# A change to a kernel

A Trainium2 kernel in raw Bass. Each change is traced through the code before it is run; then its result is given, and at the end why.

## The inputs

From the reference program:

~~~python
kernel_name = 'mk_gnn_resnorm_d2_gnn_r8_6c278c'
~~~

The reference program's inputs, by name, type and shape:

~~~text
x: float32 [6250, 512]
src: int32 [106250]
dst: int32 [106250]
L0_gnn_W1: float32 [512, 512]
L0_gnn_b1: float32 [512]
L0_gnn_W2: float32 [512, 512]
L0_gnn_b2: float32 [512]
L1_gnn_W_l: float32 [512, 512]
L1_gnn_b_l: float32 [512]
L1_gnn_W_r: float32 [512, 512]
~~~

## The kernel

This version passes the check below. Parts that the changes do not touch are left out, as marked.

~~~python
from contextlib import ExitStack
import concourse.bass as bass
from concourse import mybir
P = 128
D = 512
KD = D // P
CHUNKS = 4
GROUP = CHUNKS * P
SLOTS = 8
BODY = SLOTS * CHUNKS
SPLIT = 4
STAGE = 8
NEXTS = 2
COUNT = 16
LAG = 2
PE_LAG = 2
SUMS = 2
PAIRED = 3
HI_BANKS = 2
MINE = 4
RES = 4
EPS = 1e-5
SELF_LOOP_W = 2.0
def gnn_program(nc, n_nodes, x, src, dst, dst_groups, w1, b1, w2, b2, wl, bl, wr, out):
    fp32 = mybir.dt.float32
    fp32r = mybir.dt.float32r
    bf16 = mybir.dt.bfloat16
    i32 = mybir.dt.int32
    ALU = mybir.AluOpType
    ACT = mybir.ActivationFunctionType
    AX = mybir.AxisListType
    TILES = -(-n_nodes // P)
    ROWS = TILES * P
    GROUPS = dst_groups.shape[0]
    BODIES = GROUPS // SLOTS
    COLS = GROUPS * CHUNKS
    HALVES = -(-GROUPS // P)
    GROWS = GROUPS // HALVES
    LAST = TILES - 1
    NUMBERS = 3 * GROUPS + 1
    assert n_nodes % P and GROUPS > SLOTS
    assert GROWS * HALVES == GROUPS and BODIES * SLOTS == GROUPS and TILES >= 6
    table = [nc.dram_tensor(f"table{n}", (ROWS, D), fp32, kind="Internal").ap() for n in range(3)]
    raw_dram = nc.dram_tensor("raw_ranges", (2, GROUPS), i32, kind="Internal").ap()
    range_dram = nc.dram_tensor("ranges_dram", (1, NUMBERS), i32, kind="Internal").ap()
    ctx = ExitStack()
    with ctx:
        def sb(name, shape, dt):
            return ctx.enter_context(nc.sbuf_tensor(name, shape, dt))
        def pb(name, shape, dt=fp32):
            return ctx.enter_context(nc.psum_tensor(name, shape, dt))
        def sem(name):
            return ctx.enter_context(nc.semaphore(name))
        mine = sb("mine", [P, MINE, D], fp32)
        stage = sb("stage", [P, STAGE, D], fp32)
        rows = sb("rows", [P, SLOTS, CHUNKS * D], fp32)
        part_hi = sb("part_hi", [P, SPLIT, PAIRED * D], fp32r)
        part_lo = sb("part_lo", [P, SPLIT, PAIRED * D], fp32r)
        onehot = sb("onehot", [P, SPLIT, PAIRED, P], fp32r)
        onehot_next = sb("onehot_next", [P, NEXTS, PAIRED, P], fp32r)
        whole_hot = sb("whole_hot", [P, SPLIT, CHUNKS - PAIRED, P], fp32)
        whole_hot_next = sb("whole_hot_next", [P, NEXTS, CHUNKS - PAIRED, P], fp32)
        weight_a = sb("weight_a", [P, KD, D], fp32)
        weight_b = sb("weight_b", [P, KD, D], fp32)
        bias = sb("bias", [P, D], fp32)
        ones = sb("ones", [1, P], fp32)
        agg_sb = sb("agg_sb", [P, D], fp32)
        aggT = sb("aggT", [P, D], fp32)
        pair = sb("pair", [P, 2, D], fp32)
        z = sb("z", [P, RES, D], fp32)
        dst_rel = sb("dst_rel", [P, COLS], fp32)
        src_slot = sb("src_slot", [P, SLOTS, CHUNKS], i32)
        window = sb("window", [P, 2 * P], bf16)
        ident = sb("ident", [P, P], fp32)
        twice = sb("twice", [P, P], fp32)
        zeros = sb("zeros", [P, P], bf16)
        span = sb("span", [P, 1], fp32)
        degree = sb("degree", [P, TILES], fp32)
        dinv = sb("dinv", [P, TILES], fp32)
        rmean = sb("rmean", [P, TILES], fp32)
        share = sb("share", [P, TILES], fp32)
        stats = sb("stats", [P, 6], fp32)
        moment = sb("moment", [P, 2], fp32)
# ... lines 84 to 89 left out
        ranges = sb("ranges", [1, NUMBERS], i32)
        rows_flat = rows[:, :, :].rearrange("p s f -> p (s f)")
        at = [0]
        def early(width, dt, size=4):
            a = at[0]
            at[0] = a + -(-width * size // 4)
            v = rows_flat[:, a:at[0]]
            return v if dt == fp32 else v.bitcast(dt)
# ... lines 98 to 127 left out
        consts_made = sem("consts_made")
# ... lines 129 to 144 left out
        hots_counted = sem("hots_counted")
        counted = sem("counted")
        degree_made = sem("degree_made")
        root_made = sem("root_made")
        x_loaded = [sem(f"x_loaded{n}") for n in range(11)]
        scaled = sem("scaled")
        rel_made = sem("rel_made")
        weights_loaded = [sem(f"weights_loaded{n}") for n in range(3)]
        own_weights_made = sem("own_weights_made")
        bias_loaded = [sem(f"bias_loaded{n}") for n in range(3)]
        table_stored = [sem(f"table_stored{n}") for n in range(4)]
        src_loaded = [sem(f"src_loaded{s}") for s in range(SLOTS)]
        gathered = [sem(f"gathered{s}") for s in range(SLOTS)]
        hi_made = sem("hi_made")
        hi_ps_made = sem("hi_ps_made")
        lo_made = sem("lo_made")
        onehot_made = sem("onehot_made")
        split_free = sem("split_free")
        agg_done = [sem(f"agg_done{n}") for n in range(3)]
# ... lines 164 to 168 left out
        aggT_made = [sem(f"aggT_made{n}") for n in range(3)]
        prod_done = [sem(f"prod_done{n}") for n in range(3)]
        prod_free = [sem(f"prod_free{n}") for n in range(3)]
        pair_loaded = sem("pair_loaded")
# ... lines 173 to 179 left out
        def passes_of(eng):
            return eng.value_load(ranges[0:1, NUMBERS - 1:NUMBERS], min_val=1, max_val=TILES)
        def stand_alone(eng):
            eng.sem_inc(passed, 1)
        def as_tile(eng, value):
            tile = eng.alloc_register(f"tile{len(tiles)}")
            tiles.append(tile)
            eng.reg_mov(tile, value)
            return eng.snap(tile, min_val=0, max_val=LAST)
        def lo_of(eng, g, r):
            return as_tile(eng, eng.value_load(ranges[0:1, bass.ds(g, 1)], min_val=0, max_val=LAST) + r)
        def hi_of(eng, g, r):
            return as_tile(eng, eng.value_load(ranges[0:1, bass.ds(GROUPS + g, 1)], min_val=0, max_val=LAST) + r)
        def ahead(eng, t, k):
            return as_tile(eng, t + k)
        def back(eng, t, k):
            if isinstance(t, int):
                return t - k
            tile = eng.alloc_register(f"tile{len(tiles)}")
            tiles.append(tile)
            eng.reg_alu(tile, eng.snap(t - k), 0, ALU.max)
            return eng.snap(tile, min_val=0, max_val=LAST)
# ... lines 202 to 214 left out
        def hot_of(paired, whole, q, c):
            return paired[:, q, c, :] if c < PAIRED else whole[:, q, c - PAIRED, :]
        def compare(eng, to, width, digit, at_chunk, op):
            return eng.tensor_tensor(
                to[:, :, :],
                window[:, 0:width].rearrange("p (o n) -> p o n", o=1).to_broadcast([P, COUNT, width]),
                digit[:, bass.ds(at_chunk, COUNT)].rearrange("p (c o) -> p c o", o=1).to_broadcast([P, COUNT, width]),
                op)
        def load_piece(eng, n):
            a, b, place, _ = pieces[n]
            eng.dma_start(place, x[a * P:b * P, :].rearrange("(t p) f -> p t f", p=P)).then_inc(x_loaded[n], 16)
        block = ctx.enter_context(nc.Block())
        @block.sync
        def _(sp):
            sp.dma_start(dst_g[0:GROWS], dst_groups.rearrange("(a p) e -> p a e", p=GROWS)).then_inc(group_rows_loaded, 16)
            sp.dma_start(dst_c, dst).then_inc(edges_loaded, 16)
            for s in range(SLOTS):
                sp.dma_start(src_slot[:, s, :], src[:, s * CHUNKS:(s + 1) * CHUNKS]).then_inc(src_loaded[s], 16)
            sp.wait_ge(raw_made, 1)
            sp.dma_start(raw_dram.rearrange("m (a p) -> p m a", p=GROWS), range_i[0:GROWS],
                         allow_slow_non_contiguous=True).then_inc(raw_stored, 16)
            sp.wait_ge(raw_stored, 16)
            sp.dma_start(raw_i, raw_dram.rearrange("m (o g) -> o (m g)", o=1)).then_inc(raw_loaded, 16)
            sp.wait_ge(masked_made, 1)
            sp.dma_start(range_dram, masked_i).then_inc(masked_stored, 16)
            sp.wait_ge(masked_stored, 16)
            sp.dma_start(ranges[:, :], range_dram).then_inc(ranges_loaded, 16)
            sp.dma_start(lo_raw[:, 0:GROUPS], range_dram[0:1, 0:GROUPS].to_broadcast([P, GROUPS]))\
              .then_inc(lo_loaded, 16)
            sp.dma_start(lo_raw[:, GROUPS:GROUPS + 1], range_dram[0:1, NUMBERS - 1:NUMBERS].to_broadcast([P, 1]))\
              .then_inc(lo_loaded, 16)
            for n, (_, _, _, late) in enumerate(pieces):
                if not late:
                    load_piece(sp, n)
            sp.wait_ge(counted, 1)
            sp.wait_ge(rel_made, 1)
            sp.dma_start(bias[0:1, :], b1).then_inc(bias_loaded[0], 16)
            for n, (_, _, _, late) in enumerate(pieces):
                if late:
                    load_piece(sp, n)
            sp.wait_ge(table_stored[0], 16 * len(pieces))
            sp.dma_start(weight_a[:, :, :], w1.rearrange("(k p) n -> p k n", p=P)).then_inc(weights_loaded[0], 16)
            sp.dma_start(weight_b[:, :, :], w2.rearrange("(k p) n -> p k n", p=P)).then_inc(weights_loaded[1], 16)
            sp.wait_ge(ranges_loaded, 16)
            passes = passes_of(sp)
            for layer in range(3):
                if layer == 1:
                    sp.wait_ge(prod_done[0], TILES)
                    sp.dma_start(bias[0:1, :], b2).then_inc(bias_loaded[1], 16)
                    sp.dma_start(weight_a[:, :, :], wl.rearrange("(k p) n -> p k n", p=P))\
                      .then_inc(weights_loaded[2], 16)
                if layer == 2:
                    sp.wait_ge(prod_done[1], TILES)
                    sp.dma_start(bias[:, :], bl.to_broadcast([P, D])).then_inc(bias_loaded[2], 16)
                    sp.dma_start(weight_b[:, :, :], wr.rearrange("(k p) n -> p k n", p=P))\
                      .then_inc(weights_loaded[2], 16)
                base = sp.snap(passes * (layer * BODIES))
                with sp.Fori(0, passes) as r:
                    with sp.Fori(0, BODIES) as i:
                        n = sp.snap(base + r * BODIES + i + 1)
                        for s in range(SLOTS):
                            sp.wait_ge(gathered[s], n * (16 * CHUNKS))
                            sp.dma_start(src_slot[:, s, :], src[:, bass.ds(i * BODY + BODY + s * CHUNKS, CHUNKS)])\
                              .then_inc(src_loaded[s], 16)
            for s in range(SLOTS):
                sp.wait_ge(src_loaded[s], sp.snap(passes * (3 * BODIES * 16) + 16))
            stand_alone(sp)
        @block.gpsimd
        def _(pool):
            pool.iota(window[:, :], pattern=[[1, 2 * P]], base=0, channel_multiplier=0,
                      allow_small_or_imprecise_dtypes=True).then_inc(consts_made, 1)
            pool.memset(zeros[:, :], 0.0).then_inc(consts_made, 1)
            pool.memset(eps[:, :], EPS).then_inc(consts_made, 1)
            pool.memset(unit[:, :], 1.0).then_inc(consts_made, 1)
            pool.memset(ones[:, :], 1.0).then_inc(consts_made, 1)
            pool.memset(ident[:, :], 0.0).then_inc(consts_made, 1)
            pool.memset(twice[:, :], 0.0).then_inc(consts_made, 1)
            pool.wait_ge(consts_made, 7)
            for m, v in ((ident, 1.0), (twice, SELF_LOOP_W)):
                pool.affine_select(out=m[:, :], in_=m[:, :], compare_op=ALU.not_equal, fill=v, base=0,
                                   pattern=[[-1, P]], channel_multiplier=1).then_inc(consts_made, 1)
            pool.wait_ge(digits_made, 1)
            with pool.Fori(0, COLS // (2 * COUNT)) as i:
                for s in range(2):
                    pool.wait_ge(hots_counted, i * 2 + (s + 1))
                    stand_alone(pool)
                    compare(pool, offset[s], TILES, tile_of, (i * 2 + s) * COUNT, ALU.subtract).then_inc(offset_made, 1)
            pool.wait_ge(ranges_loaded, 16)
            passes = passes_of(pool)
            for layer in range(3):
                pool.wait_ge(table_stored[layer], 16 * (len(pieces) if layer == 0 else TILES + RES))
                base = pool.snap(passes * (layer * BODIES))
                with pool.Fori(0, passes) as r:
                    with pool.Fori(0, BODIES) as i:
                        n = pool.snap(base + r * BODIES + i)
                        for s in range(SLOTS):
                            pool.wait_ge(src_loaded[s], n * 16 + 16)
                            pool.wait_ge(split_free, n * SLOTS + (s + 1))
                            stand_alone(pool)
                            for c in range(CHUNKS):
                                pool.indirect_dma_start(
                                    rows[:, s, c * D:(c + 1) * D], None, table[layer],
                                    bass.IndirectOffsetOnAxis(ap=src_slot[:, s, c:c + 1], axis=0))\
                                    .then_inc(gathered[s], 16)
        @block.scalar
        def _(act):
            act.wait_ge(consts_made, 9)
            with act.Fori(0, COLS // (2 * COUNT)) as i:
                for s in range(2):
                    act.wait_ge(offset_made, i * 2 + (s + 1))
                    act.activation(offset[s], offset[s], ACT.Square).then_inc(squared, 1)
                    act.wait_ge(squared, i * 2 + (s + 1))
                    act.activation(tile_hot[s], offset[s], ACT.Relu, bias=unit[:, 0:1], scale=-1.0)\
                       .then_inc(tile_hot_made, 1)
            act.wait_ge(degree_made, 1)
            act.activation(degree[:, :], degree[:, :], ACT.Sqrt).then_inc(root_made, 1)
# ... lines 331 to 337 left out
            for layer in range(3):
                normed = layer > 0
                def take_sums(t):
                    act.wait_ge(turned[layer], t + 1)
                    if layer == 2:
                        act.wait_ge(mine_loaded[layer], t * 16 + 16)
                        act.activation(pair[:, 0, :], mine[:, bass.ds(t % MINE, 1), :], ACT.Copy).then_inc(own_taken, 1)
                    act.wait_ge(agg_done[layer], t + 1)
                    act.activation(agg_sb[:, :], agg_ps[:, bass.ds(t % SUMS, 1), :], ACT.Identity,
                                   scale=scale_of[layer][:, bass.ds(t, 1)]).then_inc(agg_taken[layer], 1)
                def take_turned(k):
                    act.wait_ge(turned[layer], k + 2)
                    if layer == 2:
                        act.activation(pair[:, 1, :], turn2_ps[:, :], ACT.Copy)
                    act.activation(aggT[:, :], turn_ps[:, :], ACT.Copy).then_inc(aggT_made[layer], 1)
                def relu_first(k):
                    act.wait_ge(prod_done[layer], k + 1)
                    act.wait_ge(table_stored[layer + 1], k * 16 + 16)
                    act.activation(z[:, bass.ds(k % RES, 1), :], prod_ps[:, bass.ds(k % 2, 1), :], ACT.Relu,
                                   scale=dinv[:, bass.ds(k, 1)]).then_inc(prod_free[layer], 1)
                def take_root(k):
                    act.wait_ge(stats_made[layer], k + 1)
                    slot = bass.ds(k % RES, 1)
                    act.activation(std[:, slot], moments[:, slot, 1:2], ACT.Sqrt,
                                   bias=eps[:, 0:1]).then_inc(std_made[layer], 1)
                def normalise(k):
                    act.wait_ge(factors_made[layer], k + 1)
                    zk = z[:, bass.ds(k % RES, 1), :]
                    act.activation(zk, zk, ACT.Identity, bias=mean_term[:, bass.ds(k % RES, 1)],
                                   scale=rstd[:, bass.ds(k % RES, 1)]).then_inc(own_made[layer], 1)
                def load_x(k):
                    act.wait_ge(prod_free[layer], k + 1)
                    act.dma_start(pair[:, bass.ds(k % 2, 1), :], x[bass.ds(k * P, P), :]).then_inc(pair_loaded, 16)
                def load_mine(k):
                    act.wait_ge(mine_loaded[layer], k * 16)
                    if layer == 2:
                        act.wait_ge(own_taken, k + 1)
                    act.dma_start(mine[:, bass.ds(k % MINE, 1), :], table[layer][bass.ds(k * P, P), :])\
                       .then_inc(mine_loaded[layer], 16)
                def store(k, last=False):
                    if normed:
                        act.wait_ge(own_made[layer], k + 1)
                    else:
                        act.wait_ge(prod_free[layer], k + 3)
                    if not last:
                        act.wait_ge(table_stored[layer + 1], k * 16 + 16 * RES)
                    act.dma_start(stored_to[layer][bass.ds(k * P, P), :], z[:, bass.ds(k % RES, 1), :])\
                       .then_inc(table_stored[layer + 1], 16)
# ... lines 386 to 409 left out
                        act.nop()
                    else:
                        with act.If(t > 2):
                            store(back(act, t, 3))
                        act.nop()
                        with act.If(t > 1):
                            relu_first(back(act, t, 2))
                        act.nop()
                if layer == 1:
                    act.dma_start(pair[:, 0, :], x[0:P, :]).then_inc(pair_loaded, 16)
                act.wait_ge(table_stored[layer], 16 * (len(pieces) if layer == 0 else TILES + RES))
                act.dma_start(mine[:, 0, :], table[layer][0:P, :]).then_inc(mine_loaded[layer], 16)
                act.wait_ge(mine_loaded[layer], 16)
                act.dma_start(mine[:, 1, :], table[layer][P:2 * P, :]).then_inc(mine_loaded[layer], 16)
                act.reg_mov(seen, 0)
                base = act.snap(passes * (layer * BODIES * SLOTS))
                before = [act.alloc_register(f"act_before{layer}_{s}") for s in range(LAG)]
                for s in range(LAG):
                    act.reg_mov(before[s], 0)
                with act.Fori(0, passes) as r:
                    with act.Fori(0, BODIES) as i:
                        n = act.snap(base + (r * BODIES + i) * SLOTS)
                        m = act.snap((passes * (layer * BODIES) + r * BODIES + i + 1) * (16 * CHUNKS))
                        pieces_done = act.snap(n * PAIRED)
                        for s in range(SLOTS):
                            act.wait_ge(split_free, n + (s + 1 + SLOTS - SPLIT))
                            act.wait_ge(gathered[s], m)
                            for c in range(PAIRED):
                                if c == HI_BANKS:
                                    act.activation(part_hi[:, s % SPLIT, :], rows[:, s, 0:PAIRED * D],
                                                   ACT.Copy).then_inc(hi_made, 1)
                                act.wait_ge(lo_made, pieces_done + (s * PAIRED + c + 1))
                                act.activation(hi_ps[:, (s * PAIRED + c) % HI_BANKS, :], rows[:, s, c * D:(c + 1) * D],
                                               ACT.Copy).then_inc(hi_ps_made, 1)
                            done = act.snap(before[s % LAG], min_val=0, max_val=LAST)
                            first = act.snap(seen, min_val=0, max_val=LAST)
                            with act.If(done > first):
                                with act.Fori(first, done) as t:
                                    step(as_tile(act, t))
                                act.reg_mov(seen, done)
                            act.reg_mov(before[s % LAG], hi_of(act, i * SLOTS + s, r))
                first = act.snap(seen, min_val=0, max_val=LAST)
                with act.If(first < LAST):
                    with act.Fori(first, LAST) as t:
# ... lines 454 to 476 left out
                else:
# ... lines 478 to 480 left out
                    for k in range(t - 2, t):
                        store(k, last=True)
                        relu_first(k + 1)
                    store(t, last=True)
            act.wait_ge(table_stored[3], 16 * (TILES + RES))
        @block.vector
        def _(dve):
            chain = [0]
            def link(ins):
                chain[0] += 1
                ins.then_inc(dve_chain, 1)
                dve.wait_ge(dve_chain, chain[0])
            dve.wait_ge(group_rows_loaded, 16)
            link(dve.tensor_reduce(group_range[0:GROWS, 0, :], dst_g[0:GROWS], AX.X, ALU.min))
            link(dve.tensor_reduce(group_range[0:GROWS, 1, :], dst_g[0:GROWS], AX.X, ALU.max))
            dve.tensor_scalar(range_i[0:GROWS], group_range[0:GROWS], 7, None, ALU.arith_shift_right)\
               .then_inc(raw_made, 1)
            dve.wait_ge(edges_loaded, 16)
            link(dve.tensor_scalar(dst_bits, dst_c, P - 1, None, ALU.bitwise_and))
            link(dve.tensor_copy(node_in_tile, dst_bits))
            link(dve.tensor_scalar(dst_bits, dst_c, 7, None, ALU.arith_shift_right))
            dve.tensor_copy(tile_of, dst_bits).then_inc(digits_made, 1)
            dve.tensor_copy(dst_rel[:, :], dst_c).then_inc(digits_made, 1)
            dve.wait_ge(consts_made, 9)
            dve.wait_ge(digits_made, 2)
            def hots(begin, end):
                with dve.Fori(begin, end) as i:
                    for s in range(2):
                        dve.wait_ge(hots_counted, i * 2 + (s + 1))
                        compare(dve, node_hot[s], P, node_in_tile, (i * 2 + s) * COUNT, ALU.is_equal)\
                            .then_inc(node_hot_made, 1)
            hots(0, 2)
            dve.wait_ge(raw_loaded, 16)
            link(dve.tensor_copy(raw_f, raw_i))
            lo_f, hi_f = raw_f[:, 0:GROUPS], raw_f[:, GROUPS:2 * GROUPS]
            link(dve.tensor_tensor(steps_f, hi_f, lo_f, ALU.subtract))
            link(dve.tensor_reduce(worst, steps_f, AX.X, ALU.max))
            link(dve.tensor_tensor(steps_g[:, 0:GROUPS - 1], hi_f[:, 0:GROUPS - 1], lo_f[:, 1:GROUPS], ALU.subtract))
            link(dve.tensor_reduce(worst2, steps_g[:, 0:GROUPS - 1], AX.X, ALU.max))
            link(dve.tensor_scalar(worst, worst, 1.0, None, ALU.subtract))
            link(dve.tensor_tensor(worst, worst, worst2, ALU.max))
            link(dve.tensor_reduce(worst2, steps_g[:, 0:GROUPS - 1], AX.X, ALU.min))
# ... lines 523 to 525 left out
            link(dve.tensor_tensor(steps_f[:, 0:GROUPS - reach], hi_f[:, reach:GROUPS], hi_f[:, 0:GROUPS - reach],
                                   ALU.subtract))
            link(dve.tensor_reduce(worst2, steps_f[:, 0:GROUPS - reach], AX.X, ALU.max))
            link(dve.tensor_tensor(worst2, worst2, hi_f[:, reach - 1:reach], ALU.max))
            link(dve.tensor_scalar(worst2, worst2, float(SUMS - 1), None, ALU.subtract))
            link(dve.tensor_tensor(worst, worst, worst2, ALU.max))
            link(dve.tensor_tensor(worst, worst, lo_f[:, 0:1], ALU.max))
            link(dve.tensor_scalar(keep, worst, 1.0, None, ALU.is_lt))
            link(dve.tensor_scalar(masked_f[:, 0:2 * GROUPS], raw_f, keep, None, ALU.mult))
            link(dve.scalar_tensor_tensor(out=masked_f[:, 2 * GROUPS:3 * GROUPS], in0=masked_f[:, GROUPS:2 * GROUPS],
                                          scalar=3.0, in1=masked_f[:, 0:GROUPS], op0=ALU.mult, op1=ALU.subtract))
            link(dve.tensor_scalar(masked_f[:, 3 * GROUPS:NUMBERS], keep, -float(TILES - 1), float(TILES),
                                   ALU.mult, ALU.add))
            dve.tensor_copy(masked_i, masked_f).then_inc(masked_made, 1)
            hots(2, COLS // (2 * COUNT))
            dve.wait_ge(counted, 1)
            link(dve.tensor_copy(rmean[:, :], count_ps))
            dve.tensor_scalar(degree[:, :], rmean[:, :], SELF_LOOP_W, None, ALU.add).then_inc(degree_made, 1)
            link(dve.tensor_scalar(dinv[:, :], rmean[:, :], 1.0, None, ALU.max))
            link(dve.tensor_copy(share[:, :], rmean[:, :]))
            link(dve.reciprocal(rmean[:, :], dinv[:, :]))
            link(dve.tensor_tensor(share[:, :], share[:, :], rmean[:, :], ALU.mult))
            dve.wait_ge(lo_loaded, 32)
            link(dve.tensor_copy(lo_all, lo_raw))
            link(dve.tensor_scalar(lo_all, lo_all, float(P), None, ALU.mult))
            rel = dst_rel[:, :].rearrange("p (g c) -> p g c", c=CHUNKS)
            link(dve.tensor_tensor(rel, rel, lo_all[:, 0:GROUPS].rearrange("p (g o) -> p g o", o=1)
                                   .to_broadcast([P, GROUPS, CHUNKS]), ALU.subtract))
            dve.sem_inc(rel_made, 1)
            dve.tensor_copy(span[:, :], lo_all[:, GROUPS:GROUPS + 1])
            dve.wait_ge(root_made, 1)
            link(dve.reciprocal(dinv[:, :], degree[:, :]))
            for n, (a, b, place, _) in enumerate(pieces):
                dve.wait_ge(x_loaded[n], 16)
                for t in range(a, b):
                    last = dve.tensor_scalar(place[:, t - a, :], place[:, t - a, :], dinv[:, t:t + 1], None, ALU.mult)
                last.then_inc(scaled, 1)
            dve.wait_ge(ranges_loaded, 16)
            passes = passes_of(dve)
            seen = dve.alloc_register("dve_seen")
            links = dve.alloc_register("dve_links")
            meets_two = dve.alloc_register("dve_meets_two")
# ... lines 568 to 573 left out
            for layer in range(3):
                def marked(ins):
                    ins.then_inc(linked, 1)
                    v = dve.snap(dve.snap(links) + 1)
                    dve.reg_mov(links, v)
                    return v
                def until(v):
                    dve.wait_ge(linked, v)
                    stand_alone(dve)
                def chained(ins):
                    until(marked(ins))
                def take_stats(k, f=None):
                    dve.wait_ge(prod_done[layer], k + 1)
                    dve.wait_ge(table_stored[layer + 1], k * 16 + 16)
                    slot = bass.ds(k % RES, 1)
# ... lines 589 to 609 left out
                def make_reciprocal(f):
                    dve.wait_ge(std_made[layer], f + 1)
                    slot = bass.ds(f % RES, 1)
                    return marked(dve.reciprocal(rstd[:, slot], std[:, slot]))
                def make_mean_term(f, made):
                    slot = bass.ds(f % RES, 1)
                    until(made)
                    dve.scalar_tensor_tensor(out=mean_term[:, slot], in0=moments[:, slot, 0:1], scalar=-1.0,
                                             in1=rstd[:, slot].rearrange("p (o m) -> p o m", o=1),
                                             op0=ALU.mult, op1=ALU.mult).then_inc(factors_made[layer], 1)
                def make_factors(f):
                    make_mean_term(f, make_reciprocal(f))
                def step(t):
                    with dve.If(t > 2):
                        take_stats(back(dve, t, 2), back(dve, t, 3))
                    with dve.Else():
                        with dve.If(t > 1):
                            take_stats(back(dve, t, 2))
                        dve.nop()
                if layer == 2:
                    dve.wait_ge(weights_loaded[2], 32)
                    for j in range(KD):
                        block_j = weight_b[:, j, j * P:(j + 1) * P]
                        dve.tensor_tensor(block_j, block_j, ident[:, :], ALU.add).then_inc(own_weights_made, 1)
                    dve.wait_ge(bias_loaded[2], 16)
                dve.reg_mov(seen, 0)
                before = [dve.alloc_register(f"dve_before{layer}_{s}") for s in range(LAG)]
                for s in range(LAG):
                    dve.reg_mov(before[s], 0)
                base = dve.snap(passes * (layer * BODIES * SLOTS))
                with dve.Fori(0, passes) as r:
                    with dve.Fori(0, BODIES) as i:
                        n = dve.snap(base + (r * BODIES + i) * SLOTS)
                        pieces_done = dve.snap(n * PAIRED)
                        for s in range(SLOTS):
                            dve.wait_ge(split_free, n + (s + 1 + SLOTS - SPLIT))
                            for c in range(CHUNKS):
                                made = dve.tensor_scalar(hot_of(onehot, whole_hot, s % SPLIT, c), window[:, 0:P],
                                                         dst_rel[:, bass.ds(i * BODY + (s * CHUNKS + c), 1)], None,
                                                         ALU.is_equal)
                            made.then_inc(onehot_made, 1)
                            for c in range(PAIRED):
                                dve.wait_ge(hi_ps_made, pieces_done + (s * PAIRED + c + 1))
                                dve.tensor_tensor(part_lo[:, s % SPLIT, c * D:(c + 1) * D], rows[:, s, c * D:(c + 1) * D],
                                                  hi_ps[:, (s * PAIRED + c) % HI_BANKS, :],
                                                  ALU.subtract).then_inc(lo_made, 1)
                            code = dve.value_load(ranges[0:1, bass.ds(2 * GROUPS + i * SLOTS + s, 1)], min_val=0,
                                                  max_val=2 * LAST + 1)
# ... lines 658 to 676 left out
                    dve.wait_ge(onehot_made, dve.snap(base + r * GROUPS + GROUPS))
                    chained(dve.tensor_scalar(dst_rel[:, :], dst_rel[:, :], float(P), None, ALU.subtract))
                chained(dve.tensor_scalar(dst_rel[:, :], dst_rel[:, :], span[:, :], None, ALU.add))
                if layer == 0:
                    continue
                first = dve.snap(seen, min_val=0, max_val=LAST)
                with dve.If(first < LAST):
                    with dve.Fori(first, LAST) as t:
                        step(as_tile(dve, t))
                dve.nop()
                for k in range(LAST - 2, LAST + 1):
                    take_stats(k, k - 1)
                make_factors(LAST)
        @block.tensor
        def _(pe):
            pe.wait_ge(consts_made, 9)
            wide_zeros = zeros[:, :].rearrange("p (o n) -> p o n", o=1).to_broadcast([P, KD, P])
            pe.sem_inc(hots_counted, 2)
            pe.sem_inc(lo_made, HI_BANKS)
            pe.sem_inc(split_free, SLOTS)
            pe.sem_inc(own_taken, MINE)
            for layer in range(3):
                pe.sem_inc(turned[layer], 1)
                pe.sem_inc(agg_taken[layer], SUMS - 1)
                pe.sem_inc(prod_free[layer], 2)
                pe.sem_inc(table_stored[layer + 1], 16 * RES)
            pe.matmul(count_ps, zeros[:, :], zeros[:, 0:TILES], start=True, stop=False)
            with pe.Fori(0, COLS // (2 * COUNT)) as i:
                for s in range(2):
                    pe.wait_ge(node_hot_made, i * 2 + (s + 1))
                    pe.wait_ge(tile_hot_made, i * 2 + (s + 1))
                    for c in range(COUNT):
                        last = pe.matmul(count_ps, node_hot[s][:, c, :], tile_hot[s][:, c, :], start=False, stop=False)
                    last.then_inc(hots_counted, 1)
            pe.matmul(count_ps, zeros[:, :], zeros[:, 0:TILES], start=False, stop=True).then_inc(counted, 1)
            pe.wait_ge(ranges_loaded, 16)
            passes = passes_of(pe)
            cur = pe.alloc_register("pe_cur")
            seen = pe.alloc_register("pe_seen")
            met_two = pe.alloc_register("pe_met_two")
            pe.reg_mov(met_two, 0)
            for layer in range(3):
                weight = [weight_a, weight_b, weight_a][layer]
                def multiply(k):
                    pe.wait_ge(aggT_made[layer], k + 1)
                    pe.wait_ge(prod_free[layer], k + 1)
                    to = prod_ps[:, bass.ds(k % 2, 1), :]
                    if layer < 2:
                        pe.matmul(to, ones[:, :], bias[0:1, :], start=True, stop=False)
                    for j in range(KD):
                        last = pe.matmul(to, aggT[:, j * P:(j + 1) * P], weight[:, j, :], start=(layer == 2 and j == 0),
                                         stop=(layer < 2 and j == KD - 1))
                    if layer == 2:
                        for j in range(KD):
                            last = pe.matmul(to, pair[:, 1, j * P:(j + 1) * P], weight_b[:, j, :], start=False,
                                             stop=(j == KD - 1))
                    last.then_inc(prod_done[layer], 1)
                def turn(k):
                    pe.wait_ge(agg_taken[layer], k + SUMS)
                    if layer == 2:
                        pe.wait_ge(own_taken, k + (1 + MINE))
                        for j in range(KD):
                            pe.transpose(turn2_ps[:, j * P:(j + 1) * P], pair[:, 0, j * P:(j + 1) * P], ident[:, :])
                    for j in range(KD):
                        last = pe.transpose(turn_ps[:, j * P:(j + 1) * P], agg_sb[:, j * P:(j + 1) * P], ident[:, :])
                    last.then_inc(turned[layer], 1)
                def close(t):
                    to = agg_ps[:, bass.ds(t % SUMS, 1), :]
                    if layer < 2:
                        pe.wait_ge(mine_loaded[layer], t * 16 + 16)
                        last = pe.matmul(to, twice[:, :], mine[:, bass.ds(t % MINE, 1), :], start=False, stop=True)
                    else:
                        last = pe.matmul(to, zeros[:, :], wide_zeros, start=False, stop=True)
                    last.then_inc(agg_done[layer], 1)
                def open_next(t):
                    if not isinstance(t, int):
                        pe.wait_ge(agg_taken[layer], t + 1)
                    bank = (t + 1) % SUMS
                    pe.matmul(agg_ps[:, bass.ds(bank, 1), :], zeros[:, :], wide_zeros, start=True, stop=False)
                def finish(t):
                    close(t)
                    open_next(t)
                def step(t):
                    with pe.If(t > 0):
                        multiply(back(pe, t, 1))
                    pe.nop()
                    turn(t)
                def add_chunks(t, s, paired, whole, h, chunks):
                    to = agg_ps[:, bass.ds(t % SUMS, 1), :]
                    q = s % SPLIT
                    for c in chunks:
                        hot = hot_of(paired, whole, h, c)
                        if c < PAIRED:
                            pe.matmul(to, hot, part_hi[:, q, c * D:(c + 1) * D], start=False, stop=False)
                            last = pe.matmul(to, hot, part_lo[:, q, c * D:(c + 1) * D], start=False, stop=False)
                        else:
                            last = pe.matmul(to, hot, rows[:, s, c * D:(c + 1) * D], start=False, stop=False)
                    return last
                if layer < 2:
                    pe.wait_ge(weights_loaded[layer], 16)
                    pe.wait_ge(bias_loaded[layer], 16)
                else:
                    pe.wait_ge(own_weights_made, KD)
                open_next(-1)
                pe.reg_mov(cur, 0)
                pe.reg_mov(seen, 0)
                before = [pe.alloc_register(f"pe_before{layer}_{s}") for s in range(PE_LAG)]
                for s in range(PE_LAG):
                    pe.reg_mov(before[s], 0)
                base = pe.snap(passes * (layer * BODIES * SLOTS))
                with pe.Fori(0, passes) as r:
                    with pe.Fori(0, BODIES) as i:
                        n = pe.snap(base + (r * BODIES + i) * SLOTS)
                        pieces_done = pe.snap(n * PAIRED)
                        for s in range(SLOTS):
                            lo = lo_of(pe, i * SLOTS + s, r)
# ... lines 793 to 798 left out
                            pe.wait_ge(onehot_made, n + (s + 1))
                            pe.wait_ge(hi_made, n + (s + 1))
                            pe.wait_ge(lo_made, pieces_done + ((s + 1) * PAIRED + HI_BANKS))
                            add_chunks(lo, s, onehot, whole_hot, s % SPLIT, range(CHUNKS - 1))
                            with pe.If(hi > lo):
                                add_chunks(lo, s, onehot, whole_hot, s % SPLIT, range(CHUNKS - 1, CHUNKS))
# ... lines 805 to 808 left out
                                last = add_chunks(hi, s, onehot_next, whole_hot_next, s % NEXTS, range(CHUNKS))
                                last.then_inc(split_free, 1)
                            with pe.Else():
                                add_chunks(lo, s, onehot, whole_hot, s % SPLIT, range(CHUNKS - 1, CHUNKS)).then_inc(split_free, 1)
                            pe.reg_mov(cur, hi)
                            done = pe.snap(before[s % PE_LAG], min_val=0, max_val=LAST)
# ... lines 815 to 829 left out
def kernel(x, src, dst, L0_gnn_W1, L0_gnn_b1, L0_gnn_W2, L0_gnn_b2, L1_gnn_W_l, L1_gnn_b_l, L1_gnn_W_r):
# ... lines 831 to 857 left out
    args = [nc.dram_tensor(k, v.shape, mybir.dt.from_np(v.dtype), kind="ExternalInput").ap() for k, v in arrays.items()]
    out = nc.dram_tensor("y_rows", (tiles * P, D), mybir.dt.float32, kind="ExternalOutput").ap()
# ... lines 860 to 863 left out
~~~

## The check

Each version is built for the chip and then run in the instruction-level simulator with its race detector on. The run must end, and the outputs must be finite and agree with the reference within bounds. A version can fail by a data race, a semaphore race, a deadlock, NaN or inf, wrong values, a read of memory that it has not written, or a refusal by the build. The simulator fills memory that was never written with NaN and refuses most reads of bytes that still belong to an earlier tile.

## Change 1, to the kernel above

~~~diff
--- before.py
+++ after.py
@@ -15,7 +15,8 @@
 LAG = 2
 PE_LAG = 2
 SUMS = 2
-PAIRED = 3
+PAIRED = 2
+LOW_ROW = 32
 HI_BANKS = 2
 MINE = 4
 RES = 4
@@ -62,8 +63,11 @@
         whole_hot_next = sb("whole_hot_next", [P, NEXTS, CHUNKS - PAIRED, P], fp32)
         weight_a = sb("weight_a", [P, KD, D], fp32)
         weight_b = sb("weight_b", [P, KD, D], fp32)
+        weight_l = stage[:, 0:KD, :]
+        weight_r = stage[:, KD:2 * KD, :]
         bias = sb("bias", [P, D], fp32)
-        ones = sb("ones", [1, P], fp32)
+        ones = sb("ones", [LOW_ROW + 1, P], fp32r)
+        bias_pair = sb("bias_pair", [LOW_ROW + 1, 2, D], fp32r)
         agg_sb = sb("agg_sb", [P, D], fp32)
         aggT = sb("aggT", [P, D], fp32)
         pair = sb("pair", [P, 2, D], fp32)
@@ -151,7 +155,9 @@
         rel_made = sem("rel_made")
         weights_loaded = [sem(f"weights_loaded{n}") for n in range(3)]
         own_weights_made = sem("own_weights_made")
-        bias_loaded = [sem(f"bias_loaded{n}") for n in range(3)]
+        bias_rows_loaded = sem("bias_rows_loaded")
+        bias_loaded = sem("bias_loaded")
+        bias_pair_made = sem("bias_pair_made")
         table_stored = [sem(f"table_stored{n}") for n in range(4)]
         src_loaded = [sem(f"src_loaded{s}") for s in range(SLOTS)]
         gathered = [sem(f"gathered{s}") for s in range(SLOTS)]
@@ -248,26 +254,21 @@
                     load_piece(sp, n)
             sp.wait_ge(counted, 1)
             sp.wait_ge(rel_made, 1)
-            sp.dma_start(bias[0:1, :], b1).then_inc(bias_loaded[0], 16)
+            sp.dma_start(bias[:, :], bl.to_broadcast([P, D])).then_inc(bias_loaded, 16)
+            for row in (0, LOW_ROW):
+                sp.dma_start(pair[row:row + 1, 0, :], b1).then_inc(bias_rows_loaded, 16)
+                sp.dma_start(pair[row:row + 1, 1, :], b2).then_inc(bias_rows_loaded, 16)
             for n, (_, _, _, late) in enumerate(pieces):
                 if late:
                     load_piece(sp, n)
             sp.wait_ge(table_stored[0], 16 * len(pieces))
             sp.dma_start(weight_a[:, :, :], w1.rearrange("(k p) n -> p k n", p=P)).then_inc(weights_loaded[0], 16)
             sp.dma_start(weight_b[:, :, :], w2.rearrange("(k p) n -> p k n", p=P)).then_inc(weights_loaded[1], 16)
+            sp.dma_start(weight_l, wl.rearrange("(k p) n -> p k n", p=P)).then_inc(weights_loaded[2], 16)
+            sp.dma_start(weight_r, wr.rearrange("(k p) n -> p k n", p=P)).then_inc(weights_loaded[2], 16)
             sp.wait_ge(ranges_loaded, 16)
             passes = passes_of(sp)
             for layer in range(3):
-                if layer == 1:
-                    sp.wait_ge(prod_done[0], TILES)
-                    sp.dma_start(bias[0:1, :], b2).then_inc(bias_loaded[1], 16)
-                    sp.dma_start(weight_a[:, :, :], wl.rearrange("(k p) n -> p k n", p=P))\
-                      .then_inc(weights_loaded[2], 16)
-                if layer == 2:
-                    sp.wait_ge(prod_done[1], TILES)
-                    sp.dma_start(bias[:, :], bl.to_broadcast([P, D])).then_inc(bias_loaded[2], 16)
-                    sp.dma_start(weight_b[:, :, :], wr.rearrange("(k p) n -> p k n", p=P))\
-                      .then_inc(weights_loaded[2], 16)
                 base = sp.snap(passes * (layer * BODIES))
                 with sp.Fori(0, passes) as r:
                     with sp.Fori(0, BODIES) as i:
@@ -286,10 +287,9 @@
             pool.memset(zeros[:, :], 0.0).then_inc(consts_made, 1)
             pool.memset(eps[:, :], EPS).then_inc(consts_made, 1)
             pool.memset(unit[:, :], 1.0).then_inc(consts_made, 1)
-            pool.memset(ones[:, :], 1.0).then_inc(consts_made, 1)
             pool.memset(ident[:, :], 0.0).then_inc(consts_made, 1)
             pool.memset(twice[:, :], 0.0).then_inc(consts_made, 1)
-            pool.wait_ge(consts_made, 7)
+            pool.wait_ge(consts_made, 6)
             for m, v in ((ident, 1.0), (twice, SELF_LOOP_W)):
                 pool.affine_select(out=m[:, :], in_=m[:, :], compare_op=ALU.not_equal, fill=v, base=0,
                                    pattern=[[-1, P]], channel_multiplier=1).then_inc(consts_made, 1)
@@ -318,7 +318,7 @@
                                     .then_inc(gathered[s], 16)
         @block.scalar
         def _(act):
-            act.wait_ge(consts_made, 9)
+            act.wait_ge(consts_made, 8)
             with act.Fori(0, COLS // (2 * COUNT)) as i:
                 for s in range(2):
                     act.wait_ge(offset_made, i * 2 + (s + 1))
@@ -416,6 +416,7 @@
                             relu_first(back(act, t, 2))
                         act.nop()
                 if layer == 1:
+                    act.wait_ge(bias_pair_made, 2)
                     act.dma_start(pair[:, 0, :], x[0:P, :]).then_inc(pair_loaded, 16)
                 act.wait_ge(table_stored[layer], 16 * (len(pieces) if layer == 0 else TILES + RES))
                 act.dma_start(mine[:, 0, :], table[layer][0:P, :]).then_inc(mine_loaded[layer], 16)
@@ -435,12 +436,12 @@
                             act.wait_ge(split_free, n + (s + 1 + SLOTS - SPLIT))
                             act.wait_ge(gathered[s], m)
                             for c in range(PAIRED):
-                                if c == HI_BANKS:
-                                    act.activation(part_hi[:, s % SPLIT, :], rows[:, s, 0:PAIRED * D],
-                                                   ACT.Copy).then_inc(hi_made, 1)
                                 act.wait_ge(lo_made, pieces_done + (s * PAIRED + c + 1))
                                 act.activation(hi_ps[:, (s * PAIRED + c) % HI_BANKS, :], rows[:, s, c * D:(c + 1) * D],
                                                ACT.Copy).then_inc(hi_ps_made, 1)
+                                if c == HI_BANKS - 1:
+                                    act.activation(part_hi[:, s % SPLIT, :], rows[:, s, 0:PAIRED * D],
+                                                   ACT.Copy).then_inc(hi_made, 1)
                             done = act.snap(before[s % LAG], min_val=0, max_val=LAST)
                             first = act.snap(seen, min_val=0, max_val=LAST)
                             with act.If(done > first):
@@ -501,7 +502,7 @@
             link(dve.tensor_scalar(dst_bits, dst_c, 7, None, ALU.arith_shift_right))
             dve.tensor_copy(tile_of, dst_bits).then_inc(digits_made, 1)
             dve.tensor_copy(dst_rel[:, :], dst_c).then_inc(digits_made, 1)
-            dve.wait_ge(consts_made, 9)
+            dve.wait_ge(consts_made, 8)
             dve.wait_ge(digits_made, 2)
             def hots(begin, end):
                 with dve.Fori(begin, end) as i:
@@ -555,6 +556,15 @@
             dve.tensor_copy(span[:, :], lo_all[:, GROUPS:GROUPS + 1])
             dve.wait_ge(root_made, 1)
             link(dve.reciprocal(dinv[:, :], degree[:, :]))
+            zero_row = window[0:LOW_ROW + 1, 0:P].rearrange("p (o n) -> p o n", o=1).to_broadcast([LOW_ROW + 1, 2 * KD, P])
+            link(dve.tensor_scalar(bias_pair[:, :, :].rearrange("p l (k n) -> p (l k) n", n=P), zero_row, 0.0, None, ALU.is_lt))
+            link(dve.tensor_scalar(ones[:, :], window[0:LOW_ROW + 1, 0:P], 0.0, None, ALU.is_ge))
+            dve.wait_ge(bias_rows_loaded, 64)
+            dve.tensor_copy(bias_pair[0:1, :, :], pair[0:1, :, :]).then_inc(bias_pair_made, 1)
+            low = slice(LOW_ROW, LOW_ROW + 1)
+            link(dve.tensor_copy(bias_pair[low, :, :], pair[low, :, :]))
+            dve.tensor_tensor(bias_pair[low, :, :], pair[low, :, :], bias_pair[low, :, :], ALU.subtract)\
+               .then_inc(bias_pair_made, 1)
             for n, (a, b, place, _) in enumerate(pieces):
                 dve.wait_ge(x_loaded[n], 16)
                 for t in range(a, b):
@@ -629,9 +639,9 @@
                 if layer == 2:
                     dve.wait_ge(weights_loaded[2], 32)
                     for j in range(KD):
-                        block_j = weight_b[:, j, j * P:(j + 1) * P]
+                        block_j = weight_r[:, j, j * P:(j + 1) * P]
                         dve.tensor_tensor(block_j, block_j, ident[:, :], ALU.add).then_inc(own_weights_made, 1)
-                    dve.wait_ge(bias_loaded[2], 16)
+                    dve.wait_ge(bias_loaded, 16)
                 dve.reg_mov(seen, 0)
                 before = [dve.alloc_register(f"dve_before{layer}_{s}") for s in range(LAG)]
                 for s in range(LAG):
@@ -689,7 +699,7 @@
                 make_factors(LAST)
         @block.tensor
         def _(pe):
-            pe.wait_ge(consts_made, 9)
+            pe.wait_ge(consts_made, 8)
             wide_zeros = zeros[:, :].rearrange("p (o n) -> p o n", o=1).to_broadcast([P, KD, P])
             pe.sem_inc(hots_counted, 2)
             pe.sem_inc(lo_made, HI_BANKS)
@@ -716,19 +726,19 @@
             met_two = pe.alloc_register("pe_met_two")
             pe.reg_mov(met_two, 0)
             for layer in range(3):
-                weight = [weight_a, weight_b, weight_a][layer]
+                weight = [weight_a, weight_b, weight_l][layer]
                 def multiply(k):
                     pe.wait_ge(aggT_made[layer], k + 1)
                     pe.wait_ge(prod_free[layer], k + 1)
                     to = prod_ps[:, bass.ds(k % 2, 1), :]
                     if layer < 2:
-                        pe.matmul(to, ones[:, :], bias[0:1, :], start=True, stop=False)
+                        pe.matmul(to, ones[:, :], bias_pair[:, layer, :], start=True, stop=False)
                     for j in range(KD):
                         last = pe.matmul(to, aggT[:, j * P:(j + 1) * P], weight[:, j, :], start=(layer == 2 and j == 0),
                                          stop=(layer < 2 and j == KD - 1))
                     if layer == 2:
                         for j in range(KD):
-                            last = pe.matmul(to, pair[:, 1, j * P:(j + 1) * P], weight_b[:, j, :], start=False,
+                            last = pe.matmul(to, pair[:, 1, j * P:(j + 1) * P], weight_r[:, j, :], start=False,
                                              stop=(j == KD - 1))
                     last.then_inc(prod_done[layer], 1)
                 def turn(k):
@@ -774,7 +784,7 @@
                     return last
                 if layer < 2:
                     pe.wait_ge(weights_loaded[layer], 16)
-                    pe.wait_ge(bias_loaded[layer], 16)
+                    pe.wait_ge(bias_pair_made, 2)
                 else:
                     pe.wait_ge(own_weights_made, KD)
                 open_next(-1)
~~~

### Trace

1. The diff in order.
- `PAIRED` goes 3 to 2 and `LOW_ROW = 32` is new. `part_hi`, `part_lo` and `onehot*` shrink; `whole_hot*` grows to two chunks.
- `weight_l` and `weight_r` are views of `stage` slots 0..3 and 4..7.
- `ones` becomes [33, 128] fp32r, and `bias_pair` [33, 2, 512] fp32r is new.
- The list of three `bias_loaded` semaphores becomes `bias_rows_loaded`, `bias_loaded` and `bias_pair_made`.
- SP loads `bl`, four bias rows into `pair`, and wl/wr early; the layer 1 and layer 2 reload blocks and their `prod_done` waits go.
- Pool loses the `ones` memset; `consts_made` totals drop from 9 to 8 and from 7 to 6.
- ACT gains a `bias_pair_made` wait, and its `part_hi` copy moves after `hi_ps` piece 1.
- DVE builds `bias_pair` and `ones`, and adds `ident` into `weight_r`.
- PE multiplies with `bias_pair`, `weight_l` and `weight_r`.

2. Constant counts. Pool increments for `window`, `zeros`, `eps`, `unit`, `ident` and `twice`, which is 6, then two `affine_select`, which makes 8. The wait of 6 precedes the selects, so only those six can meet it. ACT, DVE and PE wait for 8, which is the whole total. Closed.

3. Does `c == HI_BANKS - 1` still fire with `PAIRED = 2`? The loop runs c = 0, 1, and c = 1 matches, so `hi_made` rises once per slot. The old test `c == HI_BANKS` would never have fired. PE waits `hi_made` at `n + (s + 1)`: 1 at the first slot, n + 8 at slot 7. Counts agree.

4. The lo counters. PE starts `lo_made` at 2. At n = 0, s = 0, ACT waits for 1 and 2, both met, and writes banks 0 and 1. DVE waits `hi_ps_made` at 1 and 2, subtracts, and brings `lo_made` to 4. PE waits for 0 + 2 + 2 = 4. At s = 1 ACT waits for 3 before rewriting bank 0, so the first subtraction has ended. At s = 7 ACT waits for 15 and 16, and PE for 18 = 2 + 16. In the next body n = 8 and `pieces_done` = 16; ACT waits for 17, meaning 15 subtractions, so the one on bank 0 (piece 14) has finished. The last body has the same form, because 8 * 2 is even and the bank is c % 2. No two engines meet in one bank.

5. Is `part_hi` rewritten too soon? ACT waits `split_free` at n + s + 5, and 8 is the initial value. At n = 0, s = 4 it needs 9, so group 0 has been released by its last matmul. The `part_hi` write follows that wait, wherever it sits in the c loop. The same wait guards DVE's `onehot`, `whole_hot` and `part_lo` writes.

6. Chunk 2 now takes the fp32 path: `hot_of` returns `whole[:, q, 0, :]` and PE reads `rows[:, s, 1024:1536]`. ACT issues the copy that raises `hi_made` after `gathered[s]` reaches m; m is 64 times the body number, so all four gathers have landed. Pool refills slot s only at `split_free` n*8 + s + 1. At body 1, s = 0, that is 9, after PE's last read of the slot. Chunk 3 already mixed fp32 with fp32r in the same accumulation bank. Chunk 2's hot is covered because `onehot_made` sits on the last of four in-order DVE writes.

7. Can wl/wr land on x tiles still in `stage`? SP issues both after `sp.wait_ge(table_stored[0], 16 * len(pieces))`. `table_stored[0]` gets no pre-increment (PE adds only to `layer + 1`), so that value is every piece's full completion. The Trainium skill's DMA page says the full 16 means the data has landed, hence the source has been read. The DVE scaling of `stage` precedes those stores.

8. Removed SP waits: `prod_done[0]` and `prod_done[1]` guarded the overwriting of `weight_a`, `weight_b` and `bias`. Those buffers now have no second load of weights or bias, so nothing remains for them to guard. PE in layer 2 reads `weight_l` after `own_weights_made` 4, which DVE raises after `weights_loaded[2]` 32, both DMAs complete. `weight_r` diagonal blocks are each written once before that count. `bias` is read by DVE after `bias_loaded` 16, its only increment.

9. Every byte of the 33-row operands. `window` holds 0..127 in the used columns, so `is_lt` 0 gives 0 over [33, 8, 128], which is all of `bias_pair`; `is_ge` 0 gives 1 over `ones`. Both are linked. Rows 0 and 32 are then overwritten and rows 1..31 stay zero. The product is row 0 plus row 32, the rounded bias plus its remainder. Output dtype fp32r from bf16 `window` has the form of the one-hot writes.

10. Same-engine hazards in the bias build. The Trainium skill's VectorE page warns that back-to-back DVE instructions do not make a read-after-write safe. The zero fill is linked before the copies. The row 32 copy is linked before the subtraction that reads it. The row 0 copy touches other partitions. The in-place subtraction reads and writes the same elements. Its two SBUF inputs both start at partition 32, one quadrant, so the hang rule is not met. `bias_pair_made` reaches 2 only with both writes.

11. `pair` as bias staging. Four DMAs give 64 and DVE waits for 64, so no partial count passes. ACT's layer 1 load into `pair` comes after `bias_pair_made` 2, and the `load_x` calls follow it on ACT's stream. Layer 2 writes are later still. In layer 0 no printed line uses `pair`. Whether the unprinted `pieces` list places x in `pair` or in resized buffers cannot be seen.

12. Could the early DVE wait deadlock? SP issues the bias rows after `counted` and `rel_made`. DVE raises `rel_made` before the new wait, and PE raises `counted` from hots already made. SP needs no scaled piece before those loads. ACT's `root_made` needs only `degree_made`. No cycle.

13. Matmul legality: K = 33 from partition 0, N = 512 into one 2 KiB bank, both operands fp32r and written by DVE as fp32r. `start=True` opens the bank and the fp32 matmuls accumulate. For space, `part_hi` and `part_lo` lose 8 KiB each per partition, more than the 4 KiB of `bias_pair`; the total falls.

14. Left out: `pieces`, most of ACT's step driver, the second half of `take_stats`, and the `onehot_next` build. On the printed lines every counter matches. The riskiest new access is wl/wr into `stage`, closed by the `table_stored[0]` wait; next is `pair`, closed for its printed users by `bias_pair_made`. The forecast is a pass, with some residue for the unprinted placements.

Verdict before the run: it passes the check (chance of passing: 80 in 100).

### Result

The version passed the check. It also gave the right result on a Trainium2 chip.

## Why change 1 passed

A near version deadlocked:

~~~text
DeadlockException: Deadlock detected!
simulate(): machine quiescent with 5 timeline(s) still parked — deadlock:
  The program has branches, so an instruction said to be still to come may never run.
  Core 0: PE is stuck at I-19071 (FusedRegOps, just before kernel.py:780): hi_made (Sem161) is 0 and must be >= 1. Nothing found on this core adds to it.
  Core 0: ACT is stuck at I-1712 (EventSemaphore, just before kernel.py:443): split_free (Sem165) is 8 and must be >= 9. PE I-12721 (Matmult, kernel.py:783) would add 1, but comes 22 instructions after I-19071, where PE is stuck; 47 more instructions would add to it.
[cut]
~~~

From that version to this one:

~~~diff
--- before.py
+++ after.py
@@ -437,10 +437,10 @@
                             act.wait_ge(gathered[s], m)
                             for c in range(PAIRED):
-                                if c == HI_BANKS:
-                                    act.activation(part_hi[:, s % SPLIT, :], rows[:, s, 0:PAIRED * D],
-                                                   ACT.Copy).then_inc(hi_made, 1)
                                 act.wait_ge(lo_made, pieces_done + (s * PAIRED + c + 1))
                                 act.activation(hi_ps[:, (s * PAIRED + c) % HI_BANKS, :], rows[:, s, c * D:(c + 1) * D],
                                                ACT.Copy).then_inc(hi_ps_made, 1)
+                                if c == HI_BANKS - 1:
+                                    act.activation(part_hi[:, s % SPLIT, :], rows[:, s, 0:PAIRED * D],
+                                                   ACT.Copy).then_inc(hi_made, 1)
                             done = act.snap(before[s % LAG], min_val=0, max_val=LAST)
                             first = act.snap(seen, min_val=0, max_val=LAST)
~~~

The most fragile place is the producer of `hi_made`. With `PAIRED` cut to 2, `for c in range(PAIRED)` visits only 0 and 1, while `HI_BANKS` stays 2. The old test `if c == HI_BANKS:` therefore never holds, no `part_hi` copy is emitted, and nothing raises `hi_made`.

The near version shows this. PE is stuck because "hi_made (Sem161) is 0 and must be >= 1. Nothing found on this core adds to it". ACT is stuck at `split_free` 8, needing 9, since the `split_free` increment of PE lies behind that wait.

In the passing version `if c == HI_BANKS - 1:` matches c = 1, so each slot emits one copy and one increment, meeting `pe.wait_ge(hi_made, n + (s + 1))`. In the kernel before the change, `PAIRED = 3` made c reach 2, so the old test fired.

Moving the copy after the `hi_ps` activation loses no protection: the waits on `split_free` and `gathered[s]` still stand before the c loop. The rule comes from the code and the message: a semaphore wait needs an increment that is actually emitted.

One new reuse of memory, wl/wr into `stage`, follows `sp.wait_ge(table_stored[0], 16 * len(pieces))`.

The trace in hindsight. Step 3 decided it: it found that c = 1 matches and that the old test "would never have fired", exactly the near version's fault. Step 4's counts recount correctly: waits of 1 and 2 met by the initial 2, then 4, 18 and 17. Step 5's 9 matches the ACT threshold in the message.

Steps 11 and 14 rest on left-out lines: the placement in `pieces`, the rest of the ACT driver, `take_stats` and the `onehot_next` build. Step 7 also assumes those pieces lie in buffers whose stores are counted. The pass in the simulator settles these doubts for the check, and the chip result was right as well.

To carry over. When a loop bound is lowered, check every equality test on the loop index inside it: a test against another constant can stop matching, and the semaphore increment it guards then disappears while its wait remains.
